# A change to a kernel

A Trainium2 kernel in raw Bass. Each change is traced through the code before it is run; then its result is given, and at the end why.

## The inputs

The reference program's inputs, by name, type and shape:

~~~text
r_user_rep: float32 [512, 512]
r_indices: int32 [512, 50]
L0_rec_item_embeddings: float32 [12500, 512]
L0_rec_W_fuse: float32 [1024, 512]
L0_rec_b_fuse: float32 [512]
L0_rec_W_proj: float32 [512, 12500]
L0_rec_b_proj: float32 [12500]
~~~

## The kernel

This version passes the check below. Parts that the changes do not touch are left out, as marked.

~~~python
from contextlib import ExitStack
import concourse.bass as bass
from concourse import mybir
P = 128
F32 = mybir.dt.float32
F32R = mybir.dt.float32r
I32 = mybir.dt.int32
ALU = mybir.AluOpType
ACT = mybir.ActivationFunctionType
AX_X = mybir.AxisListType.X
TILES = 4
HK = 4
CHUNK = 500
RESIDENT = 8
ROUNDS = 8
UNITS = 7
PASSING = 17
STATIC = PASSING + 1
BASE = STATIC + 1
SORTED = 24
RING = 9
HOME_AT = 8
LAPS_AT = 13
DVE_FIRST = 11
PE_FIRST = PASSING - DVE_FIRST
PE_LAST = 2
AHEAD = 5
TURN_EVERY = RESIDENT + 1
HOME_AFTER = 12
OUT_SLOTS = 3
BIAS_SLOTS = 8
LO_ROW = 32
def retrieval_scores(nc, user_t_in, indices, table, w_fuse, b_fuse, last_item, w_proj, b_proj, out):
    H, B = user_t_in.shape
    K = indices.shape[1] // TILES
    V = table.shape[0]
    CHUNKS = V // CHUNK
    LAST = V - 1
    COLUMNS = SORTED + K
    assert B == TILES * P and H == HK * P and V % CHUNK == 0 and CHUNKS == RESIDENT + 1 + 2 * ROUNDS
    assert BASE < SORTED < K and AHEAD + 2 * (RESIDENT - 2) == PASSING
    user_dram = user_t_in.rearrange("(k p) n -> k p n", p=P)
    wf_dram = w_fuse.rearrange("(s k p) n -> s p k n", s=2, p=P)
# ... lines 44 to 46 left out
    with ExitStack() as ctx:
        def sb(name, shape, dt=F32):
            return ctx.enter_context(nc.sbuf_tensor(name, shape, dt))
        def sem(name):
            return ctx.enter_context(nc.semaphore(name))
        w_hi = sb("w_hi", [P, 2 * UNITS, 2, CHUNK], F32R)
        w_lo = sb("w_lo", [P, 2 * UNITS, 2, CHUNK], F32R)
        w_raw = sb("w_raw", [P, 2, HK, CHUNK])
        f_hi = sb("f_hi", [P, TILES, HK, P], F32R)
        f_lo = sb("f_lo", [P, TILES, HK, P], F32R)
        early = sb("early", [P, 2, HK, 512])
        user_t = early[:, 0, :, 0:B]
        wf_user = early[:, 1, :, 0:H]
        bias = early[:, :, :, :].rearrange("p a k n -> p (a k) n")
        raws = [w_raw[:, 0, :, :], w_raw[:, 1, :, :]] + [
            early[:, a, :, :].rearrange("p k n -> p (k n)")[:, 0:HK * CHUNK].rearrange("p (k n) -> p k n", n=CHUNK)
            for a in range(2)]
        out_sb = sb("out_sb", [P, OUT_SLOTS, CHUNK])
        key_left = sb("key_left", [P, 2, K])
        key_sorted = sb("key_sorted", [P, SORTED])
        mask = sb("mask", [P, TILES, SORTED])
        rows = sb("rows", [P, TILES, COLUMNS + 1], I32)
        lap_row = sb("lap_row", [P, TILES], I32)
        n_inner = sb("n_inner", [P, TILES])
        most = sb("most", [P, TILES])
        over = sb("over", [P, 2, TILES])
        taken = sb("taken", [P, 2, TILES])
        laps_i = sb("laps_i", [1, TILES], I32)
        n_left = sb("n_left", [P, TILES])
        bf_col = sb("bf_col", [P, HK])
        ident = sb("ident", [P, P])
        with ExitStack() as first:
            def fb(name, shape, dt=F32):
                return first.enter_context(nc.sbuf_tensor(name, shape, dt))
            w0_hi = fb("w0_hi", [P, HK, CHUNK], F32R)
            w0_lo = fb("w0_lo", [P, HK, CHUNK], F32R)
            ring = fb("ring", [P, RING, H])
            home = fb("home", [P, H])
            total = fb("total", [P, H])
            last_rows = fb("last_rows", [P, H])
            wf_ret = fb("wf_ret", [P, HK, H])
            ret_t = fb("ret_t", [P, HK, P])
        part_out = sb("part_out", [P, 2, 2, CHUNK])
        kept_sums = sb("kept_sums", [P, 2, 2, CHUNK])
        s_hi = sb("s_hi", [P, 2, 4, 2, P], F32R)
        s_lo = sb("s_lo", [P, 2, 4, 2, P], F32R)
        one_bias = sb("one_bias", [P, 512])
        f_sum = sb("f_sum", [P, 2, HK * P])
        s_sum = sb("s_sum", [P, 4, 2 * P])
        t_sums = sb("t_sums", [P, 2, 2, CHUNK])
        pair_bias = [[t[:, j, 0:CHUNK] for j in range(2)] for t in (
            f_sum, s_sum[:, :, :].rearrange("p (a b) n -> p a (b n)", a=2))]
        pair_out = [part_out[:, 0, :, :], part_out[:, 1, :, :], out_sb[:, 0:2, :]]
        pairs_ps = [ctx.enter_context(nc.psum_tensor(f"pair{i}", [P, 2, 512], F32)) for i in range(4)]
        banks = [pairs_ps[i // 2][:, i % 2, :] for i in range(8)]
        idx = out_sb[:, 0, 0:TILES * K].bitcast(I32)
        key = out_sb[:, 0, TILES * K:2 * TILES * K]
        flags = out_sb[:, 1, 0:TILES * K]
        bias_rows = total[:, 0:CHUNK]
        bias_split = f_lo[:, TILES - 1, :, :].rearrange("p k n -> p (k n)")[:, 0:CHUNK]
        bias_pick = f_hi[:, TILES - 1, 0, 0:RESIDENT]
        kept = ([ret_t[:, k, :] for k in range(HK)] + [out_sb[:, 2, j * P:(j + 1) * P] for j in range(3)]
                + [out_sb[:, 1, CHUNK - P:CHUNK]])
        fused_ps = banks[0:HK]
        total_ps = banks[4]
        wide_ps = banks[5:8]
        first_ps = wide_ps[2]
        single_ps = banks[0:TILES]
        b_ps, c_ps = pairs_ps[0], pairs_ps[1]
        a_ps = pairs_ps[2:4]
        first_idx_landed = sem("first_idx_landed")
        idx_landed = sem("idx_landed")
# ... lines 119 to 127 left out
        bias_landed = [sem(f"bias_landed{s}") for s in range(BIAS_SLOTS)]
        out_stored = [sem(f"out_stored{s}") for s in range(OUT_SLOTS)]
        slot_landed = [sem(f"slot_landed{p}") for p in range(RING)]
        home_landed = [sem(f"home_landed{t}") for t in range(TILES)]
# ... lines 132 to 164 left out
        s_hi_ready = sem("s_hi_ready")
        s_lo_ready = sem("s_lo_ready")
        one_bias_landed = sem("one_bias_landed")
        pair_landed = [[sem(f"pair_landed{x}_{h}") for h in range(2)] for x in range(2 * 2)]
        pair_bias_landed = [[sem(f"pair_bias_landed{i}_{j}") for j in range(2)] for i in range(2)]
        t_summed = sem("t_summed")
        unit_hi = sem("unit_hi")
        unit_lo = sem("unit_lo")
        a_done = sem("a_done")
# ... lines 174 to 178 left out
        sum_kept = sem("sum_kept")
# ... lines 180 to 183 left out
        def raw_of(c):
            return c if c < 4 else c % 2
        def raw_uses(c):
            return 1 if c < 4 else c // 2
        def chunk_unit(of, c, k):
            if c % RESIDENT == 0:
                return (w0_hi, w0_lo)[of][:, k:k + 2, :]
            return (w_hi, w_lo)[of][:, 2 * (c - 1) + k // 2, :, :]
        def chunk_rows(of, c, k):
            if c % RESIDENT == 0:
                return (w0_hi, w0_lo)[of][:, k, :]
            return (w_hi, w_lo)[of][:, 2 * (c - 1) + k // 2, k % 2, :]
        def pair_chunk(i, j):
            return RESIDENT + 1 + 2 * i + j
        def pair_raw(i, j):
            return (2 + j) if i % 2 else (1 - j)
        def b_block(i, k, j):
            return raws[pair_raw(i, j)][:, 2 * k:2 * k + 2, :]
        def unit(of, i, u):
            return (w_hi, w_lo)[of][:, UNITS * (i % 2) + u, :, :]
        B11, T2, B21, T3, T1, T4, B22 = range(UNITS)
        def unit_source(i, u):
            return {B11: b_block(i, 0, 0), B21: b_block(i, 1, 0), B22: b_block(i, 1, 1), T3: b_block(i, 0, 1),
                    T1: t_sums[:, 0, :, :], T2: t_sums[:, 1, :, :], T4: t_sums[:, 1, :, :]}[u]
        def units_made(i, u):
            return UNITS * i + u + 1
        def pair_loads(i):
            return i // 2 + 1
        def place(t, i):
            return (PASSING * t + i) % RING
        def slot_uses(t, i):
            return (PASSING * t + i) // RING + 1
        def last_add(t):
            return PASSING - 1 - PE_LAST if t == 1 else PASSING - 1
        def adds_done(t, i):
            return (0, DVE_FIRST, DVE_FIRST + PASSING - PE_LAST, DVE_FIRST + 2 * PASSING - PE_LAST)[t] + i + 1
        def turn_bank(t):
            return wide_ps[(TURN_EVERY * t - 2) % 3] if t else first_ps
        def group_bank(t, c):
            return wide_ps[(TURN_EVERY * t + c + (c == RESIDENT - 1 and t + 1 < TILES)) % 3]
        def group_of(t, c):
            return TILES * c + t if c >= RESIDENT else RESIDENT * t + c
        def wait_evacuated(engine, g):
            if g < RESIDENT:
                engine.wait_ge(first_evacuated, g + 1)
            else:
                engine.wait_ge(evacuated, g - RESIDENT + 1)
        block = ctx.enter_context(nc.Block())
        @block.sync
        def _(sp):
            def load_chunk(c):
                for h in range(2):
                    if c >= 4:
                        sp.wait_ge(lo_ready, 2 * (c - 4 if c < 6 else c - 2) + h + 1)
                    sp.dma_start(raws[raw_of(c)][:, 2 * h:2 * h + 2, :], w_proj[c, :, 2 * h:2 * h + 2, :])\
                      .then_inc(w_landed[raw_of(c)][h], 16)
            def load_bias(c):
                sp.dma_start(bias[:, c % BIAS_SLOTS:c % BIAS_SLOTS + 1, 0:CHUNK],
                             bp_dram[:, c * CHUNK:(c + 1) * CHUNK].unsqueeze(1).to_broadcast([P, 1, CHUNK]))\
                  .then_inc(bias_landed[c % BIAS_SLOTS], 16)
            def store(t, c):
                g = group_of(t, c)
                wait_evacuated(sp, g)
                sp.dma_start(out_dram[t, :, c * CHUNK:(c + 1) * CHUNK], out_sb[:, g % OUT_SLOTS, :])\
                  .then_inc(out_stored[g % OUT_SLOTS], 16)
            sp.dma_start(idx[:, 0:K], indices[:, 0:K]).then_inc(first_idx_landed, 16)
            for k in range(HK):
# ... lines 251 to 261 left out
            load_chunk(1)
            sp.dma_start(wf_ret[:], wf_dram[1]).then_inc(wf_ret_landed, 16)
            sp.wait_ge(user_fused, 1)
            sp.wait_ge(slot_landed[place(0, PASSING - 1)], 16 * slot_uses(0, PASSING - 1))
            for c in range(2, 6):
                load_chunk(c)
            for c in range(RESIDENT):
                if c < 2:
                    load_chunk(c + 6)
                store(0, c)
                if c == RESIDENT - 3:
                    sp.wait_ge(lo_ready, 8)
                if c >= RESIDENT - 3:
                    for b in range(3 * (c - RESIDENT + 3), min(3 * (c - RESIDENT + 4), BIAS_SLOTS)):
                        load_bias(b)
            def load_pair(i):
                for j in range(2):
                    for k in range(2):
                        sp.dma_start(b_block(i, k, j), w_proj[pair_chunk(i, j), :, 2 * k:2 * k + 2, :])\
                          .then_inc(pair_landed[pair_raw(i, j)][k], 16)
            def load_pair_bias(i):
                for j in range(2):
                    c = pair_chunk(i, j)
                    sp.dma_start(pair_bias[i % 2][j].unsqueeze(1),
                                 bp_dram[:, c * CHUNK:(c + 1) * CHUNK].unsqueeze(1).to_broadcast([P, 1, CHUNK]))\
                      .then_inc(pair_bias_landed[i % 2][j], 16)
            def store_pair(i, n):
                e = 4 * i + n
                half, j = ((0, 0), (1, 1), (1, 0), (0, 1))[n]
                c = pair_chunk(i, j)
                sp.wait_ge(pair_evacuated, e + 1)
                sp.dma_start(out_pairs[half, :, :, c * CHUNK:(c + 1) * CHUNK], pair_out[e % OUT_SLOTS])\
                  .then_inc(pair_stored[e % OUT_SLOTS], 16)
            for c in range(RESIDENT):
                store(1, c)
                if c == 0:
                    load_chunk(RESIDENT)
                if c == 1:
                    sp.wait_ge(lo_ready, 2 * RESIDENT)
                    for k in range(2):
                        sp.dma_start(b_block(0, k, 0), w_proj[pair_chunk(0, 0), :, 2 * k:2 * k + 2, :])\
                          .then_inc(pair_landed[pair_raw(0, 0)][k], 16)
            for c in range(RESIDENT):
                store(2, c)
            sp.wait_ge(f_ready, HK * TILES)
            sp.dma_start(one_bias[:, 0:CHUNK].unsqueeze(1),
                         bp_dram[:, RESIDENT * CHUNK:(RESIDENT + 1) * CHUNK].unsqueeze(1).to_broadcast([P, 1, CHUNK]))\
              .then_inc(one_bias_landed, 16)
            for c in range(RESIDENT):
                store(3, c)
                if c == 1:
                    sp.wait_ge(lo_ready, 2 * (RESIDENT + 1))
                    for k in range(2):
                        sp.dma_start(b_block(0, k, 1), w_proj[pair_chunk(0, 1), :, 2 * k:2 * k + 2, :])\
                          .then_inc(pair_landed[pair_raw(0, 1)][k], 16)
            load_pair(1)
            sp.wait_ge(s_lo_ready, 2)
            load_pair_bias(0)
            load_pair_bias(1)
            for t in range(TILES):
                store(t, RESIDENT)
            for i in range(ROUNDS):
                if i + 2 < ROUNDS:
                    sp.wait_ge(unit_lo, units_made(i, B22))
                    load_pair(i + 2)
                if i:
                    store_pair(i - 1, 2)
                    if i + 1 < ROUNDS and i > 0:
                        load_pair_bias(i + 1)
                    store_pair(i - 1, 3)
                store_pair(i, 0)
                store_pair(i, 1)
            store_pair(ROUNDS - 1, 2)
            for q in range(2):
                sp.wait_ge(last_evacuated, q + 1)
                c = CHUNKS - 1
                sp.dma_start(out_dram[2 * q, :, c * CHUNK:(c + 1) * CHUNK], pair_out[(4 * ROUNDS - 1) % OUT_SLOTS][:, q, :])\
                  .then_inc(last_stored, 16)
            for s in range(OUT_SLOTS):
                sp.wait_ge(out_stored[s], 16 * len(range(s, TILES * (RESIDENT + 1), OUT_SLOTS)))
                sp.wait_ge(pair_stored[s], 16 * len(range(s, 4 * ROUNDS - 1, OUT_SLOTS)))
            sp.wait_ge(last_stored, 32)
        @block.gpsimd
        def _(pool):
            nc.gpsimd.memset(ident[:], 0.0).then_inc(zeroed, 1)
            nc.gpsimd.memset(rows[:, :, COLUMNS:COLUMNS + 1], 0).then_inc(padded, 1)
            nc.gpsimd.memset(total[:], 0.0).then_inc(total_zeroed, 1)
            pool.wait_ge(zeroed, 1)
            nc.gpsimd.affine_select(out=ident[:], in_=ident[:], compare_op=ALU.not_equal, fill=1.0, base=0,
                                    pattern=[[-1, P]], channel_multiplier=1).then_inc(ident_ready, 1)
            def gather(to, column, **how):
                return nc.gpsimd.indirect_dma_start(
                    out=to, out_offset=None, in_=table,
                    in_offset=bass.IndirectOffsetOnAxis(ap=column, axis=0), **how)
            def place_free(t, i):
                q = PASSING * t + i - RING
                if q < 0:
                    return
                u, j = q // PASSING, q % PASSING
                if u == 0 and j == PASSING - 1:
                    pool.wait_ge(ret_turned, 1)
                elif u == 0 and j >= DVE_FIRST:
                    pool.wait_ge(slot_summed, j - DVE_FIRST + 1)
                elif j > last_add(u):
                    pool.wait_ge(ret_turned, u + 1)
                else:
                    pool.wait_ge(added, adds_done(u, j))
            def gather_home(t):
                if t:
                    pool.wait_ge(home_added, t)
                gather(home[:], rows[:, t, 0:1]).then_inc(home_landed[t], 16)
            def more_laps(t):
                if t == 0:
                    pool.wait_ge(laps_ready, 1)
                pool.wait_ge(rest_ready, t + 1)
                laps = pool.value_load(laps_i[0:1, t:t + 1], min_val=2, max_val=COLUMNS - PASSING)
                with pool.Fori(1, laps) as lap:
                    pool.wait_ge(lap_row_set[t], lap)
                    pool.wait_ge(home_landed[t], lap * 16)
                    pool.sem_inc(lap_ready, 1)
                    gather(home[:], lap_row[:, t:t + 1], compute_op=ALU.add).then_inc(home_landed[t], 16)
            for t in range(TILES):
                for i in range(PASSING):
                    if t == 0 and (i == 0 or (i + 1) % 8 == 0):
                        pool.wait_ge(rows_ready, (i + 1) // 8 + 1)
                    elif i == 0:
                        pool.wait_ge(rows_ready, SORTED // 8 + t)
                    if i == HOME_AT:
                        gather_home(t)
                    if i == LAPS_AT:
                        more_laps(t)
                    place_free(t, i)
                    skip = {} if t == 0 and i < RING else {"bounds_check": LAST - 1, "oob_is_err": False}
                    gather(ring[:, place(t, i), :], rows[:, t, i + 1:i + 2], **skip)\
                        .then_inc(slot_landed[place(t, i)], 16)
        @block.scalar
        def _(act):
            for k in range(HK):
                act.dma_start(user_t[:, k, :], user_dram[k]).then_inc(user_landed[k], 16)
            def split_hi(c, halves=(0, 1)):
                for h in halves:
                    act.wait_ge(w_landed[raw_of(c)][h], 16 * raw_uses(c))
                    if c >= RESIDENT and h == 0:
                        act.wait_ge(projected, group_of(TILES - 1, c - RESIDENT) + 1)
                    nc.scalar.copy(chunk_unit(0, c, 2 * h), raws[raw_of(c)][:, 2 * h:2 * h + 2, :])\
                      .then_inc(hi_ready, 1)
            def keep(i):
                nc.scalar.activation(kept[i], ident[:], ACT.Copy, scale=mask[:, 0, DVE_FIRST + i + 1:DVE_FIRST + i + 2])\
                  .then_inc(kept_ready, 1)
            def mean(t):
                act.wait_ge(ret_turned, t + 1)
                if t:
                    act.wait_ge(fused, HK * t)
                for k in range(HK):
                    nc.scalar.mul(ret_t[:, k, :], turn_bank(t)[:, k * P:(k + 1) * P], 1.0 / K).then_inc(ret_ready, 1)
            def fused_hi(t, parts=range(HK)):
                for n in parts:
                    act.wait_ge(fused, HK * t + n + 1)
                    nc.scalar.activation(f_hi[:, t, n, :], fused_ps[n][:, t * P:(t + 1) * P], ACT.Identity,
                                         bias=bf_col[:, n:n + 1]).then_inc(f_hi_ready, 1)
            def keep_last(j):
                act.wait_ge(mask_ready, 2)
                act.wait_ge(fused, HK)
                nc.scalar.activation(ret_t[:, j, :], ident[:], ACT.Copy,
                                     scale=mask[:, 1, last_add(1) + j + 2:last_add(1) + j + 3]).then_inc(kept_ready, 1)
            def evacuate_first(c):
                act.wait_ge(projected, c + 1)
                if c >= OUT_SLOTS:
                    act.wait_ge(out_stored[c % OUT_SLOTS], 16 * (c // OUT_SLOTS))
                nc.scalar.copy(out_sb[:, c % OUT_SLOTS, :], group_bank(0, c)[:, 0:CHUNK]).then_inc(first_evacuated, 1)
            act.wait_ge(ident_ready, 1)
            act.wait_ge(mask_ready, 1)
            for i in range(PE_FIRST):
                keep(i)
            nc.scalar.copy(bias_pick, ident[:, 0:RESIDENT]).then_inc(bias_hi_ready, 1)
            act.wait_ge(bias_hi_ready, 1)
            nc.scalar.copy(bias_pick[LO_ROW:LO_ROW + RESIDENT, :],
                           ident[LO_ROW:LO_ROW + RESIDENT, LO_ROW:LO_ROW + RESIDENT]).then_inc(bias_hi_ready, 1)
            act.wait_ge(bias_rows_landed, 32)
            nc.scalar.copy(bias_split, bias_rows).then_inc(bias_hi_ready, 1)
            split_hi(0)
            split_hi(1)
# ... lines 444 to 464 left out
            def s_hi_of(q):
                act.wait_ge(s_summed, q + 1)
                nc.scalar.copy(s_hi[:, q, :, :, :].rearrange("p a k n -> p (a k n)"),
                               s_sum[:, :, :].rearrange("p a n -> p (a n)")).then_inc(s_hi_ready, 1)
            def unit_hi_of(i, u):
                if u in (B11, B21):
                    act.wait_ge(pair_landed[pair_raw(i, 0)][u == B21], 16 * pair_loads(i))
                elif u == B22:
                    act.wait_ge(pair_landed[pair_raw(i, 1)][1], 16 * pair_loads(i))
                else:
                    act.wait_ge(t_summed, 4 * i + {T1: 1, T2: 2, T3: 3, T4: 4}[u])
                if i == 0:
                    act.wait_ge(projected, group_of(TILES - 1, 1 + u // 2) + 1)
                elif i == 1:
                    act.wait_ge(projected, group_of(TILES - 1, 1 + (UNITS + u) // 2) + 1)
                elif u in (B21,):
                    act.wait_ge(c_done, i - 1)
                elif u in (T1, B22):
                    act.wait_ge(b_done, 2 * (i - 2) + (1 if u == T1 else 2))
                else:
                    act.wait_ge(a_done, 4 * (i - 2) + {B11: 1, T2: 2, T3: 3, T4: 4}[u])
                nc.scalar.copy(unit(0, i, u), unit_source(i, u)).then_inc(unit_hi, 1)
            def keep_sum(i, n):
                act.wait_ge(a_done, 4 * i + n + 1)
                if n == 1 and i:
                    act.wait_ge(pair_evacuated, 4 * (i - 1) + 4)
                elif n == 2:
                    act.wait_ge(pair_evacuated, 4 * i + 1)
                elif n == 0 and i:
                    act.wait_ge(pair_evacuated, 4 * (i - 1) + 2)
                nc.scalar.copy(kept_sums[:, n % 2, :, :], a_ps[i % 2][:, :, 0:CHUNK]).then_inc(sum_kept, 1)
            def seed_b(i):
                act.wait_ge(pair_bias_landed[i % 2][1], 16 * (i // 2 + 1))
                if i:
                    act.wait_ge(pair_evacuated, 4 * (i - 1) + 4)
                else:
                    act.wait_ge(evacuated, TILES * RESIDENT - RESIDENT + 2)
                nc.scalar.copy(b_ps[:, :, 0:CHUNK], pair_bias[i % 2][1].unsqueeze(1).to_broadcast([P, 2, CHUNK]))\
                  .then_inc(b_seeded, 1)
            def seed_c(i):
                act.wait_ge(pair_bias_landed[i % 2][0], 16 * (i // 2 + 1))
                if i:
                    act.wait_ge(pair_evacuated, 4 * (i - 1) + 1)
                else:
                    act.wait_ge(evacuated, TILES * RESIDENT - RESIDENT + 4)
                nc.scalar.copy(c_ps[:, :, 0:CHUNK], pair_bias[i % 2][0].unsqueeze(1).to_broadcast([P, 2, CHUNK]))\
                  .then_inc(c_seeded, 1)
            s_hi_of(0)
            split_hi(RESIDENT)
            unit_hi_of(0, B11)
            s_hi_of(1)
            for u in range(T2, UNITS):
                unit_hi_of(0, u)
            seed_b(0)
            seed_c(0)
            for i in range(ROUNDS):
                more = i + 1 < ROUNDS
                if more:
                    unit_hi_of(i + 1, B11)
                    unit_hi_of(i + 1, T2)
                keep_sum(i, 0)
                if more:
                    unit_hi_of(i + 1, B21)
                    unit_hi_of(i + 1, T3)
                keep_sum(i, 1)
                if i:
                    seed_b(i)
                if more:
                    unit_hi_of(i + 1, T1)
                    unit_hi_of(i + 1, T4)
                keep_sum(i, 2)
                if more:
                    seed_c(i + 1)
                    unit_hi_of(i + 1, B22)
        @block.vector
        def _(dve):
            steps = [0]
            def then(instruction):
                steps[0] += 1
                instruction.then_inc(dve_step, 1)
                dve.wait_ge(dve_step, steps[0])
            def keys(a, b):
                here, raw = key[:, a:b], idx[:, a:b]
                then(nc.vector.tensor_scalar(here, raw, 0.0, float(V), ALU.is_lt, ALU.mult))
                then(nc.vector.scalar_tensor_tensor(here, raw, float(LAST), here, ALU.min, ALU.add))
                then(nc.vector.tensor_scalar(here, here, 0.0, -1.0, ALU.max, ALU.mult))
# ... lines 551 to 573 left out
            def count():
                then(nc.vector.tensor_scalar(flags, key[:], -float(LAST), None, ALU.is_gt))
                nc.vector.tensor_reduce(n_inner[:], flags.rearrange("p (t k) -> p t k", k=K), AX_X, ALU.add)\
                  .then_inc(counted, 1)
            def count_columns():
                dve.wait_ge(counts_moved, 1)
                then(nc.vector.tensor_reduce(most[:], first_ps[:, :].rearrange("a (t p) -> a t p", p=P), AX_X, ALU.max))
                nc.vector.tensor_scalar(over[:, 0, :], most[:], BASE + 0.5, float(SORTED - BASE), ALU.is_gt, ALU.mult)
                then(nc.vector.tensor_scalar(over[:, 1, :], most[:], SORTED + 0.5, float(K), ALU.is_gt, ALU.mult))
                then(nc.vector.scalar_tensor_tensor(most[:], over[:, 0, :], float(BASE), over[:, 1, :],
                                                    ALU.add, ALU.add))
                nc.vector.tensor_scalar(laps_i[:], most[0:1, :], float(PASSING), None, ALU.subtract).then_inc(laps_ready, 1)
            def count_left():
                then(nc.vector.tensor_scalar(taken[:, 0, :], n_inner[:], 1.0, None, ALU.max))
                then(nc.vector.scalar_tensor_tensor(taken[:, 1, :], n_inner[:], float(STATIC), taken[:, 0, :],
                                                    ALU.max, ALU.subtract))
                nc.vector.scalar_tensor_tensor(n_left[:], taken[:, 1, :], float(K), most[:], ALU.add, ALU.subtract)\
                  .then_inc(n_left_ready, 1)
                dve.wait_ge(n_left_ready, 1)
                dve.wait_ge(last_landed, 16)
            def add(t, i):
                here = ring[:, place(t, i), :]
                dve.wait_ge(slot_landed[place(t, i)], 16 * slot_uses(t, i))
                if t == 0 and i == 0:
                    nc.vector.tensor_scalar(total_ps[:], here, mask[:, 0, 1:2], None, ALU.mult).then_inc(added, 1)
                    return
                if i == 0:
                    dve.wait_ge(last_added, t + 1)
                elif t and i == HOME_AFTER + 1:
                    dve.wait_ge(home_added, t + 1)
                else:
                    dve.wait_ge(added, adds_done(t, i - 1))
                if i == last_add(t):
                    dve.wait_ge(ret_turned, t)
                nc.vector.scalar_tensor_tensor(total[:] if i == last_add(t) else total_ps[:], here,
                                               mask[:, t, i + 1:i + 2], total_ps[:], ALU.mult, ALU.add).then_inc(added, 1)
# ... lines 610 to 635 left out
            def split_lo(c, halves=(0, 1)):
                for h in halves:
                    dve.wait_ge(hi_ready, 2 * c + h + 1)
                    raw, hi, lo = raws[raw_of(c)], chunk_unit(0, c, 2 * h), chunk_unit(1, c, 2 * h)
                    step = 1 if c < RESIDENT else 2
                    for k in range(0, 2, step):
                        m = nc.vector.tensor_tensor(lo[:, k:k + step, :], raw[:, 2 * h + k:2 * h + k + step, :],
                                                    hi[:, k:k + step, :].bitcast(F32), ALU.subtract)
                    m.then_inc(lo_ready, 1)
            def bias_lo():
                dve.wait_ge(bias_hi_ready, 3)
                nc.vector.tensor_tensor(bias_split[LO_ROW:LO_ROW + RESIDENT, :], bias_rows[LO_ROW:LO_ROW + RESIDENT, :],
                                        bias_split[LO_ROW:LO_ROW + RESIDENT, :].bitcast(F32), ALU.subtract)\
                  .then_inc(bias_lo_ready, 1)
            def fused_lo(t, parts=range(HK)):
                for n in parts:
                    dve.wait_ge(f_hi_ready, HK * t + n + 1)
                    nc.vector.scalar_tensor_tensor(f_lo[:, t, n, :], fused_ps[n][:, t * P:(t + 1) * P],
                                                   bf_col[:, n:n + 1], f_hi[:, t, n, :].bitcast(F32),
                                                   ALU.add, ALU.subtract).then_inc(f_ready, 1)
            def evacuate(t, c):
                g = group_of(t, c)
                dve.wait_ge(projected, g + 1)
                if g >= OUT_SLOTS:
                    dve.wait_ge(out_stored[g % OUT_SLOTS], 16 * (g // OUT_SLOTS))
                if c < RESIDENT:
                    ps, row = group_bank(t, c), bias[:, c, 0:CHUNK]
                    if t == 1:
                        dve.wait_ge(bias_landed[c], 16)
                else:
                    ps, row = single_ps[t], one_bias[:, 0:CHUNK]
                    if t == 0:
                        dve.wait_ge(one_bias_landed, 16)
                nc.vector.tensor_tensor(out_sb[:, g % OUT_SLOTS, :], ps[:, 0:CHUNK], row, ALU.add).then_inc(evacuated, 1)
            def add_pair(t, i):
                add(t, i)
                add(t, i + 1)
            def s_sums(q):
                if q == 0:
                    dve.wait_ge(f_ready, HK * TILES)
                else:
                    dve.wait_ge(s_lo_ready, q)
                f_of = [[f_sum[:, a, 2 * k * P:2 * (k + 1) * P] for k in range(2)] for a in range(2)]
                nc.vector.tensor_tensor(f_sum[:, :, :].rearrange("p a n -> p (a n)"),
                                        f_hi[:, 2 * q:2 * q + 2, :, :].rearrange("p t k n -> p (t k n)").bitcast(F32),
                                        f_lo[:, 2 * q:2 * q + 2, :, :].rearrange("p t k n -> p (t k n)").bitcast(F32),
                                        ALU.add).then_inc(f_summed, 1)
                dve.wait_ge(f_summed, q + 1)
                nc.vector.tensor_tensor(s_sum[:, 0, :], f_of[1][0], f_of[1][1], ALU.add).then_inc(s_step, 1)
                nc.vector.tensor_tensor(s_sum[:, 2, :], f_of[0][0], f_of[1][0], ALU.subtract)
                dve.wait_ge(s_step, 2 * q + 1)
                nc.vector.tensor_tensor(s_sum[:, 1, :], s_sum[:, 0, :], f_of[0][0], ALU.subtract).then_inc(s_step, 1)
                dve.wait_ge(s_step, 2 * q + 2)
                nc.vector.tensor_tensor(s_sum[:, 3, :], f_of[0][1], s_sum[:, 1, :], ALU.subtract).then_inc(s_summed, 1)
            def s_lo_of(q):
                dve.wait_ge(s_hi_ready, q + 1)
                nc.vector.tensor_tensor(s_lo[:, q, :, :, :].rearrange("p a k n -> p (a k n)"),
                                        s_sum[:, :, :].rearrange("p a n -> p (a n)"),
                                        s_hi[:, q, :, :, :].rearrange("p a k n -> p (a k n)").bitcast(F32),
                                        ALU.subtract).then_inc(s_lo_ready, 1)
            def t_sum(i, n):
                here, there = [t_sums[:, x, :, :] for x in range(2)]
                if n == 1:
                    dve.wait_ge(pair_landed[pair_raw(i, 0)][0], 16 * pair_loads(i))
                    dve.wait_ge(pair_landed[pair_raw(i, 1)][0], 16 * pair_loads(i))
                    if i:
                        dve.wait_ge(unit_lo, units_made(i - 1, T1))
                    m = nc.vector.tensor_tensor(here, b_block(i, 0, 1), b_block(i, 0, 0), ALU.subtract)
                elif n == 2:
                    dve.wait_ge(pair_landed[pair_raw(i, 1)][1], 16 * pair_loads(i))
                    dve.wait_ge(t_summed, 4 * i + 1)
                    if i:
                        dve.wait_ge(unit_lo, units_made(i - 1, T4))
                    m = nc.vector.tensor_tensor(there, b_block(i, 1, 1), here, ALU.subtract)
                elif n == 3:
                    m = nc.vector.tensor_tensor(b_block(i, 0, 1), b_block(i, 1, 1), b_block(i, 0, 1), ALU.subtract)
                else:
                    dve.wait_ge(pair_landed[pair_raw(i, 0)][1], 16 * pair_loads(i))
                    dve.wait_ge(unit_lo, units_made(i, T2))
                    m = nc.vector.tensor_tensor(there, b_block(i, 1, 0), there, ALU.subtract)
                m.then_inc(t_summed, 1)
            def unit_lo_of(i, u):
                dve.wait_ge(unit_hi, units_made(i, u))
                nc.vector.tensor_tensor(unit(1, i, u), unit_source(i, u), unit(0, i, u).bitcast(F32), ALU.subtract)\
                  .then_inc(unit_lo, 1)
            def evacuate_pair(i, n):
                e = 4 * i + n
                if n == 0:
                    dve.wait_ge(c_done, i + 1)
                    dve.wait_ge(sum_kept, 3 * i + 1)
                    ps, with_it = c_ps, kept_sums[:, 0, :, :]
                elif n == 1:
                    dve.wait_ge(b_done, 2 * i + 1)
                    dve.wait_ge(sum_kept, 3 * i + 3)
                    ps, with_it = b_ps, kept_sums[:, 0, :, :]
                elif n == 2:
                    dve.wait_ge(a_done, 4 * i + 4)
                    ps, with_it = a_ps[i % 2], pair_bias[i % 2][0].unsqueeze(1).to_broadcast([P, 2, CHUNK])
                else:
                    dve.wait_ge(b_done, 2 * i + 2)
                    ps, with_it = b_ps, kept_sums[:, 1, :, :]
                if e >= OUT_SLOTS:
                    dve.wait_ge(pair_stored[e % OUT_SLOTS], 16 * (e // OUT_SLOTS))
                elif e == 2:
                    for s in range(2):
                        dve.wait_ge(out_stored[s], 16 * len(range(s, TILES * (RESIDENT + 1), OUT_SLOTS)))
                nc.vector.tensor_tensor(pair_out[e % OUT_SLOTS], ps[:, :, 0:CHUNK], with_it, ALU.add)\
                  .then_inc(pair_evacuated, 1)
            dve.wait_ge(first_idx_landed, 16)
            keys(0, K)
            sort(0)
            dve.wait_ge(idx_landed, 16)
            keys(K, TILES * K)
            count()
            sort(1)
            sort(2)
# ... lines 752 to 781 left out
            for t in range(TILES):
                for c in range(RESIDENT):
                    if t + 1 < TILES and c < RESIDENT - 2:
                        if AHEAD + 2 * c < last_add(t + 1):
                            add_pair(t + 1, AHEAD + 2 * c)
                        if AHEAD + 2 * c + 1 == HOME_AFTER:
                            add_home(t + 1)
                    if t == 0 and c in (0, 1, 2, RESIDENT - 2):
                        split_lo(min(c + 4, RESIDENT - 1))
                    if t + 2 < TILES and c >= RESIDENT - 2:
                        if c == RESIDENT - 2:
                            add_last(t + 2)
                        add_pair(t + 2, 2 * (c - RESIDENT + 2))
                    if c == RESIDENT - 1 and t + 1 < TILES:
                        fused_lo(t + 1)
                    if t == TILES - 1:
# ... lines 798 to 805 left out
                        elif c == 3:
                            unit_lo_of(0, B11)
                            s_lo_of(1)
                        elif c == 5:
                            t_sum(0, 1)
                            t_sum(0, 2)
                        elif c == 6:
                            t_sum(0, 3)
                            unit_lo_of(0, T2)
                        elif c == 7:
                            t_sum(0, 4)
                            unit_lo_of(0, B21)
                    if t:
                        evacuate(t, c)
                if t + 2 < TILES:
                    add(t + 2, 4)
            unit_lo_of(0, T3)
            for t in range(TILES):
                evacuate(t, RESIDENT)
                if t < 3:
                    unit_lo_of(0, T1 + t)
            for i in range(ROUNDS):
                more = i + 1 < ROUNDS
                if more:
                    t_sum(i + 1, 1)
                    t_sum(i + 1, 2)
                if i:
                    evacuate_pair(i - 1, 2)
                if more:
                    unit_lo_of(i + 1, B11)
                    t_sum(i + 1, 3)
                    unit_lo_of(i + 1, T2)
                    t_sum(i + 1, 4)
                if i:
                    evacuate_pair(i - 1, 3)
                if more:
                    unit_lo_of(i + 1, B21)
                    unit_lo_of(i + 1, T3)
                evacuate_pair(i, 0)
                if more:
                    unit_lo_of(i + 1, T1)
                    unit_lo_of(i + 1, T4)
                evacuate_pair(i, 1)
                if more:
                    unit_lo_of(i + 1, B22)
            evacuate_pair(ROUNDS - 1, 2)
            e = 4 * ROUNDS - 1
            dve.wait_ge(pair_stored[e % OUT_SLOTS], 16 * (e // OUT_SLOTS))
            for q in range(2):
                dve.wait_ge(last_done, q + 1)
                nc.vector.tensor_tensor(pair_out[e % OUT_SLOTS][:, q, :], b_ps[:, q, 0:CHUNK], kept_sums[:, 1, q, :],
                                        ALU.add).then_inc(last_evacuated, 1)
        @block.tensor
        def _(pe):
            def user_part(k):
                pe.wait_ge(user_landed[k], 16)
                pe.wait_ge(wf_user_landed[k], 16)
                for n in range(HK):
                    m = nc.tensor.matmul(fused_ps[n][:, :], wf_user[:, k, n * P:(n + 1) * P], user_t[:, k, :],
                                         start=(k == 0), stop=(k == HK - 1))
                return m
            def sum_in(rows_in, taken, first=False, last=False, ps=first_ps):
                for k in range(HK):
                    m = nc.tensor.matmul(ps[:, k * P:(k + 1) * P], rows_in[:, k * P:(k + 1) * P], taken,
                                         start=(first and k == 0), stop=last, skip_group_check=True)
                return m
            def turn_sum(t):
                wait_evacuated(pe, group_of(t - 1, RESIDENT - 4))
                if t == 1:
                    for j in range(PE_LAST):
                        i = last_add(1) + 1 + j
                        pe.wait_ge(kept_ready, PE_FIRST + j + 1)
                        pe.wait_ge(slot_landed[place(1, i)], 16 * slot_uses(1, i))
                        sum_in(ring[:, place(1, i), :], ret_t[:, j, :], first=(j == 0), ps=turn_bank(1))
                    pe.wait_ge(added, adds_done(1, last_add(1)))
                    sum_in(total[:], ident[:], last=True, ps=turn_bank(1)).then_inc(ret_turned, 1)
                    return
                pe.wait_ge(added, adds_done(t, PASSING - 1))
# ... lines 884 to 886 left out
            def fuse(t):
                if t == 0:
                    pe.wait_ge(wf_ret_landed, 16)
                for n in range(HK):
                    for k in range(HK):
                        if n == 0:
                            pe.wait_ge(ret_ready, HK * t + k + 1)
                        m = nc.tensor.matmul(fused_ps[n][:, t * P:(t + 1) * P], wf_ret[:, k, n * P:(n + 1) * P],
                                             ret_t[:, k, :], start=False, stop=(k == HK - 1), skip_group_check=True)
                    m.then_inc(fused, 1)
            def project(t, c, ps, first=False, halfway=None, begun=False):
                for k in range(HK):
                    if (begun or c == RESIDENT and t == 0) and k % 2 == 0:
                        pe.wait_ge(lo_ready, 2 * c + k // 2 + 1)
                    if first:
                        pe.wait_ge(f_ready, HK * t + k + 1)
                    if halfway is not None and k == HK // 2:
                        turn_sum(halfway)
                    hi, lo = chunk_rows(0, c, k), chunk_rows(1, c, k)
                    for f, w, begin in ((f_hi, hi, k == 0 and not begun), (f_hi, lo, False), (f_lo, hi, False)):
                        m = nc.tensor.matmul(ps[:, 0:CHUNK], f[:, t, k, :], w, start=begin,
                                             stop=(f is f_lo and k == HK - 1))
                m.then_inc(projected, 1)
            def project_resident(t, c, halfway=None):
                g = group_of(t, c)
                if c == RESIDENT - 1 and t + 1 < TILES or t and c == 0:
                    wait_evacuated(pe, g - 2)
                elif g >= 3:
                    wait_evacuated(pe, g - 3)
                if g == 0:
                    pe.wait_ge(bias_lo_ready, 1)
                if t == 0:
                    nc.tensor.matmul(group_bank(t, c)[:, 0:CHUNK],
                                     bias_pick[:, c:c + 1].to_broadcast([P, P]),
                                     bias_split, start=True, stop=False)
                project(t, c, group_bank(t, c), first=(c == 0), halfway=halfway, begun=(t == 0))
            def sum_slot(i):
                pe.wait_ge(kept_ready, i - DVE_FIRST + 1)
                pe.wait_ge(slot_landed[place(0, i)], 16 * slot_uses(0, i))
                return sum_in(ring[:, place(0, i), :], kept[i - DVE_FIRST], first=(i == DVE_FIRST), last=(i == PASSING - 1))
# ... lines 927 to 935 left out
            user_part(3).then_inc(user_fused, 1)
            pe.wait_ge(laps_ready, 1)
            for i in range(DVE_FIRST, PASSING):
                if i == PASSING - 1:
                    pe.wait_ge(home_added, 1)
                    sum_in(total[:], ident[:])
                m = sum_slot(i)
                m.then_inc(slot_summed if i < PASSING - 1 else ret_turned, 1)
            fuse(0)
            for t in range(TILES):
                for c in range(RESIDENT):
                    halfway = t + 1 if c == RESIDENT - 2 and t + 1 < TILES else None
                    project_resident(t, c, halfway)
                    if halfway is not None:
                        fuse(halfway)
            for t in range(TILES):
                project(t, RESIDENT, single_ps[t])
            def block_product(i, u, ps, rows_of, start=False, stop=False, pairs=range(2)):
                pe.wait_ge(unit_lo, units_made(i, u))
                for q in pairs:
                    for k in range(2):
                        f, f_rest = rows_of(q, k)
                        hi, lo = unit(0, i, u)[:, k, :], unit(1, i, u)[:, k, :]
                        nc.tensor.matmul(ps[:, q, 0:CHUNK], f, hi, start=start and k == 0, stop=False,
                                         skip_group_check=True)
                        nc.tensor.matmul(ps[:, q, 0:CHUNK], f, lo, start=False, stop=False, skip_group_check=True)
                        m = nc.tensor.matmul(ps[:, q, 0:CHUNK], f_rest, hi, start=False, stop=stop and k == 1,
                                             skip_group_check=True)
                return m
            def f_rows(half, k0):
                return lambda q, k: (f_hi[:, 2 * q + half, k0 + k, :], f_lo[:, 2 * q + half, k0 + k, :])
            def s_rows(n):
                return lambda q, k: (s_hi[:, q, n, k, :], s_lo[:, q, n, k, :])
            pe.wait_ge(evacuated, TILES * RESIDENT - RESIDENT)
            for i in range(ROUNDS):
                a = a_ps[i % 2]
                if i >= 2:
                    pe.wait_ge(pair_evacuated, 4 * (i - 2) + 3)
                block_product(i, B11, a, f_rows(0, 0), start=True).then_inc(a_done, 1)
                if i:
                    pe.wait_ge(pair_evacuated, 4 * (i - 1) + 2)
                    block_product(i - 1, B22, b_ps, s_rows(3), stop=True).then_inc(b_done, 1)
                else:
                    pe.wait_ge(s_lo_ready, 2)
                pe.wait_ge(sum_kept, 3 * i + 1)
                block_product(i, T2, a, s_rows(1)).then_inc(a_done, 1)
                pe.wait_ge(c_seeded, i + 1)
                block_product(i, B21, c_ps, f_rows(0, 2), stop=True).then_inc(c_done, 1)
                pe.wait_ge(sum_kept, 3 * i + 2)
                block_product(i, T3, a, s_rows(2)).then_inc(a_done, 1)
                pe.wait_ge(b_seeded, i + 1)
                block_product(i, T1, b_ps, s_rows(0)).then_inc(b_done, 1)
                pe.wait_ge(sum_kept, 3 * i + 3)
                block_product(i, T4, a, f_rows(1, 2), stop=True).then_inc(a_done, 1)
            pe.wait_ge(pair_evacuated, 4 * (ROUNDS - 1) + 2)
            for q in range(2):
                block_product(ROUNDS - 1, B22, b_ps, s_rows(3), stop=True, pairs=(q,)).then_inc(last_done, 1)
def kernel(**inputs):
    import numpy as np
    import concourse.bacc as bacc
    from concourse.bass_utils import run_bass_kernel_spmd
    nc = bacc.Bacc("TRN2", target_bir_lowering=False, num_devices=1, dynamic_dma_scratch_size=8192)
    user, indices, table, w_fuse, b_fuse, w_proj, b_proj = (np.asarray(inputs[name]) for name in (
        "r_user_rep", "r_indices", "L0_rec_item_embeddings", "L0_rec_W_fuse", "L0_rec_b_fuse", "L0_rec_W_proj",
        "L0_rec_b_proj"))
    laid = {
# ... lines 1002 to 1006 left out
        "last_item": table[-1:],
        "w_proj": w_proj.reshape(HK, P, -1, CHUNK).transpose(2, 1, 0, 3),
        "b_proj": b_proj,
    }
    arrays, args = {}, []
    for name, a in laid.items():
        arrays[name] = np.ascontiguousarray(a)
        args.append(nc.dram_tensor(name, a.shape, mybir.dt.from_np(a.dtype), kind="ExternalInput").ap())
    shape = (user.shape[0], w_proj.shape[1])
    args.append(nc.dram_tensor("logits", shape, F32, kind="ExternalOutput").ap())
    retrieval_scores(nc, *args)
# ... lines 1018 to 1020 left out
~~~

## The check

Each version is built for the chip and then run in the instruction-level simulator with its race detector on. The run must end, and the outputs must be finite and agree with the reference within bounds. A version can fail by a data race, a semaphore race, a deadlock, NaN or inf, wrong values, a read of memory that it has not written, or a refusal by the build. The simulator fills memory that was never written with NaN and refuses most reads of bytes that still belong to an earlier tile. The race detector takes semaphore waits and drains, with what follows from them, as order. Queue order serves between TensorE's matmuls and transposes, except in the row-tile case below; on another engine it does not order a compute instruction's write after an earlier compute instruction's read, whatever the distance. It also counts as data races, when nothing orders them, two engines on one PSUM bank and 32-partition quadrant, reads included; two matmuls from different row tiles of one tiling mode into one bank and quadrant; and two Pool instructions in which different Q7 cores both read or both write the same 16 partitions, the cores being counted from each operand's start partition. A wait on an engine's compute instruction covers its earlier compute instructions. Most reads of SBUF or PSUM bytes last written under another tensor's name are refused, padding included.

## Change 1, to the kernel above

~~~diff
--- before.py
+++ after.py
@@ -87,15 +87,17 @@
             wf_ret = fb("wf_ret", [P, HK, H])
             ret_t = fb("ret_t", [P, HK, P])
         part_out = sb("part_out", [P, 2, 2, CHUNK])
-        kept_sums = sb("kept_sums", [P, 2, 2, CHUNK])
+        odd_sum = sb("odd_sum", [P, 2, CHUNK])
+        odd_bias = sb("odd_bias", [P, 2, CHUNK])
         s_hi = sb("s_hi", [P, 2, 4, 2, P], F32R)
         s_lo = sb("s_lo", [P, 2, 4, 2, P], F32R)
         one_bias = sb("one_bias", [P, 512])
         f_sum = sb("f_sum", [P, 2, HK * P])
         s_sum = sb("s_sum", [P, 4, 2 * P])
         t_sums = sb("t_sums", [P, 2, 2, CHUNK])
+        kept_sums = [f_sum[:, :, 0:CHUNK], odd_sum[:, :, :]]
         pair_bias = [[t[:, j, 0:CHUNK] for j in range(2)] for t in (
-            f_sum, s_sum[:, :, :].rearrange("p (a b) n -> p a (b n)", a=2))]
+            s_sum[:, :, :].rearrange("p (a b) n -> p a (b n)", a=2), odd_bias)]
         pair_out = [part_out[:, 0, :, :], part_out[:, 1, :, :], out_sb[:, 0:2, :]]
         pairs_ps = [ctx.enter_context(nc.psum_tensor(f"pair{i}", [P, 2, 512], F32)) for i in range(4)]
         banks = [pairs_ps[i // 2][:, i % 2, :] for i in range(8)]
@@ -274,11 +276,13 @@
                 if c >= RESIDENT - 3:
                     for b in range(3 * (c - RESIDENT + 3), min(3 * (c - RESIDENT + 4), BIAS_SLOTS)):
                         load_bias(b)
+            def load_block(i, k, j):
+                sp.dma_start(b_block(i, k, j), w_proj[pair_chunk(i, j), :, 2 * k:2 * k + 2, :])\
+                  .then_inc(pair_landed[pair_raw(i, j)][k], 16)
             def load_pair(i):
                 for j in range(2):
                     for k in range(2):
-                        sp.dma_start(b_block(i, k, j), w_proj[pair_chunk(i, j), :, 2 * k:2 * k + 2, :])\
-                          .then_inc(pair_landed[pair_raw(i, j)][k], 16)
+                        load_block(i, k, j)
             def load_pair_bias(i):
                 for j in range(2):
                     c = pair_chunk(i, j)
@@ -299,8 +303,7 @@
                 if c == 1:
                     sp.wait_ge(lo_ready, 2 * RESIDENT)
                     for k in range(2):
-                        sp.dma_start(b_block(0, k, 0), w_proj[pair_chunk(0, 0), :, 2 * k:2 * k + 2, :])\
-                          .then_inc(pair_landed[pair_raw(0, 0)][k], 16)
+                        load_block(0, k, 0)
             for c in range(RESIDENT):
                 store(2, c)
             sp.wait_ge(f_ready, HK * TILES)
@@ -312,14 +315,21 @@
                 if c == 1:
                     sp.wait_ge(lo_ready, 2 * (RESIDENT + 1))
                     for k in range(2):
-                        sp.dma_start(b_block(0, k, 1), w_proj[pair_chunk(0, 1), :, 2 * k:2 * k + 2, :])\
-                          .then_inc(pair_landed[pair_raw(0, 1)][k], 16)
-            load_pair(1)
-            sp.wait_ge(s_lo_ready, 2)
-            load_pair_bias(0)
-            load_pair_bias(1)
+                        load_block(0, k, 1)
+                if c == 3:
+                    load_block(1, 0, 0)
+                if c == 4:
+                    sp.wait_ge(s_lo_ready, 2)
+                    load_pair_bias(0)
+                if c == 5:
+                    load_block(1, 0, 1)
+                if c == 7:
+                    load_block(1, 1, 1)
             for t in range(TILES):
                 store(t, RESIDENT)
+                if t == 0:
+                    load_block(1, 1, 0)
+            load_pair_bias(1)
             for i in range(ROUNDS):
                 if i + 2 < ROUNDS:
                     sp.wait_ge(unit_lo, units_made(i, B22))
@@ -492,7 +502,7 @@
                     act.wait_ge(pair_evacuated, 4 * i + 1)
                 elif n == 0 and i:
                     act.wait_ge(pair_evacuated, 4 * (i - 1) + 2)
-                nc.scalar.copy(kept_sums[:, n % 2, :, :], a_ps[i % 2][:, :, 0:CHUNK]).then_inc(sum_kept, 1)
+                nc.scalar.copy(kept_sums[n % 2], a_ps[i % 2][:, :, 0:CHUNK]).then_inc(sum_kept, 1)
             def seed_b(i):
                 act.wait_ge(pair_bias_landed[i % 2][1], 16 * (i // 2 + 1))
                 if i:
@@ -516,13 +526,17 @@
             for u in range(T2, UNITS):
                 unit_hi_of(0, u)
             seed_b(0)
+            unit_hi_of(1, B11)
+            keep_sum(0, 0)
             seed_c(0)
+            unit_hi_of(1, T2)
             for i in range(ROUNDS):
                 more = i + 1 < ROUNDS
-                if more:
-                    unit_hi_of(i + 1, B11)
-                    unit_hi_of(i + 1, T2)
-                keep_sum(i, 0)
+                if i:
+                    if more:
+                        unit_hi_of(i + 1, B11)
+                        unit_hi_of(i + 1, T2)
+                    keep_sum(i, 0)
                 if more:
                     unit_hi_of(i + 1, B21)
                     unit_hi_of(i + 1, T3)
@@ -723,17 +737,17 @@
                 if n == 0:
                     dve.wait_ge(c_done, i + 1)
                     dve.wait_ge(sum_kept, 3 * i + 1)
-                    ps, with_it = c_ps, kept_sums[:, 0, :, :]
+                    ps, with_it = c_ps, kept_sums[0]
                 elif n == 1:
                     dve.wait_ge(b_done, 2 * i + 1)
                     dve.wait_ge(sum_kept, 3 * i + 3)
-                    ps, with_it = b_ps, kept_sums[:, 0, :, :]
+                    ps, with_it = b_ps, kept_sums[0]
                 elif n == 2:
                     dve.wait_ge(a_done, 4 * i + 4)
                     ps, with_it = a_ps[i % 2], pair_bias[i % 2][0].unsqueeze(1).to_broadcast([P, 2, CHUNK])
                 else:
                     dve.wait_ge(b_done, 2 * i + 2)
-                    ps, with_it = b_ps, kept_sums[:, 1, :, :]
+                    ps, with_it = b_ps, kept_sums[1]
                 if e >= OUT_SLOTS:
                     dve.wait_ge(pair_stored[e % OUT_SLOTS], 16 * (e // OUT_SLOTS))
                 elif e == 2:
@@ -821,12 +835,15 @@
                     add(t + 2, 4)
             unit_lo_of(0, T3)
             for t in range(TILES):
+                if t == TILES - 1:
+                    t_sum(1, 1)
                 evacuate(t, RESIDENT)
                 if t < 3:
                     unit_lo_of(0, T1 + t)
+            t_sum(1, 2)
             for i in range(ROUNDS):
                 more = i + 1 < ROUNDS
-                if more:
+                if more and i:
                     t_sum(i + 1, 1)
                     t_sum(i + 1, 2)
                 if i:
@@ -853,7 +870,7 @@
             dve.wait_ge(pair_stored[e % OUT_SLOTS], 16 * (e // OUT_SLOTS))
             for q in range(2):
                 dve.wait_ge(last_done, q + 1)
-                nc.vector.tensor_tensor(pair_out[e % OUT_SLOTS][:, q, :], b_ps[:, q, 0:CHUNK], kept_sums[:, 1, q, :],
+                nc.vector.tensor_tensor(pair_out[e % OUT_SLOTS][:, q, :], b_ps[:, q, 0:CHUNK], kept_sums[1][:, q, :],
                                         ALU.add).then_inc(last_evacuated, 1)
         @block.tensor
         def _(pe):
@@ -948,7 +965,7 @@
                     project_resident(t, c, halfway)
                     if halfway is not None:
                         fuse(halfway)
-            for t in range(TILES):
+            for t in range(TILES - 1):
                 project(t, RESIDENT, single_ps[t])
             def block_product(i, u, ps, rows_of, start=False, stop=False, pairs=range(2)):
                 pe.wait_ge(unit_lo, units_made(i, u))
@@ -976,6 +993,7 @@
                     pe.wait_ge(pair_evacuated, 4 * (i - 1) + 2)
                     block_product(i - 1, B22, b_ps, s_rows(3), stop=True).then_inc(b_done, 1)
                 else:
+                    project(TILES - 1, RESIDENT, single_ps[TILES - 1])
                     pe.wait_ge(s_lo_ready, 2)
                 pe.wait_ge(sum_kept, 3 * i + 1)
                 block_product(i, T2, a, s_rows(1)).then_inc(a_done, 1)
~~~

### Trace

1. The hunks, in order.
 - Tensors: `kept_sums` [P,2,2,500] goes; `odd_sum` and `odd_bias` [P,2,500] come. `kept_sums[0]` is `f_sum[:, :, 0:CHUNK]` and `kept_sums[1]` is `odd_sum`. `pair_bias[0]` moves to `s_sum`, `pair_bias[1]` to `odd_bias`.
 - SP: `load_block` factored out; round 1's four blocks and `load_pair_bias(0)` move among the stores of t=3 and chunk 8, and `load_pair_bias(1)` behind them.
 - ACT: `keep_sum` indexing; `unit_hi_of(1, B11)`, `keep_sum(0, 0)`, `seed_c(0)`, `unit_hi_of(1, T2)` reordered.
 - DVE: `evacuate_pair` operands; `t_sum(1, 1)` and `t_sum(1, 2)` hoisted; the final add's index.
 - PE: `project(3, 8)` moves behind round 0's B11 product.

2. Space and layout. 8000 bytes per partition leave and 4000 + 4000 arrive, so the total and later offsets are unchanged. `first` closes before `part_out`, so these tensors reuse its bytes if the stack hands them out again in order: `part_out` over `w0_hi`, `odd_sum` and `odd_bias` over the halves of `w0_lo`. Chunk 8 still uses w0, since `c % RESIDENT == 0`. Question: can either write precede the last w0 read, now that `project(3, 8)` is later?
 - `odd_bias` is first written by `load_pair_bias(1)`, after `store(3, RESIDENT)`. That store waits for evacuated 28 (group 35), and DVE's evacuation waits for projected 36. All w0 reads are done.
 - `odd_sum` is first written by `keep_sum(0, 1)` after `a_done` 2, the T2 product, which PE issues after `project(3, 8)`. A wait on an engine's compute instruction covers its earlier compute instructions.
 - `part_out` is first written after `c_done` 1, later still. All three are ordered.

3. `f_sum` as `kept_sums[0]`. Its last old reader is s_sums(1), whose final `s_sum[:, 3, :]` instruction increments `s_summed`. ACT waits for `s_summed` 2 in `s_hi_of(1)`, before `keep_sum(0, 0)`. The earlier `s_sum[:, 2, :]` read, without an increment, is covered too. `evacuate_pair` reads exactly the 2 × 500 columns ACT wrote, under the name `f_sum`. Reuse: `keep_sum(i, 2)` waits for pair_evacuated 4i+1, and `keep_sum(i+1, 0)` for 4i+2, after evacuation n=1. Both `kept_sums` entries are three-dimensional views whose shape matches the PSUM slice.

4. `s_sum` as `pair_bias[0]`. The rearrangement gives [P,2,512], so `t[:, j, 0:CHUNK]` lies inside. `load_pair_bias(0)` follows `sp.wait_ge(s_lo_ready, 2)`: `s_lo_of(1)` read `s_sum` and had waited for ACT's read through `s_hi_ready` 2. It is refilled by `load_pair_bias(2)` only after `store_pair(0, 2)`, hence after `evacuate_pair(0, 2)`, which waits for `a_done` 4. PE reached that product past `c_seeded` 1 and `b_seeded` 1, so every reader is finished.

5. Round 1 blocks over `bias`. `pair_raw(1, 0)` = 2 and `pair_raw(1, 1)` = 3, the halves of `early`. In elements of a half, bias slots occupy 0–499, 512–1011, 1024–1523, 1536–2035; block k=0 is 0–999 and k=1 is 1000–1999.
 - `load_block(1, 0, 0)` touches slots 0 and 1, after store(3,3): evacuated through c=3.
 - `load_block(1, 0, 1)` touches slots 4 and 5, after store(3,5).
 - `load_block(1, 1, 1)` touches slots 5, 6, 7, after store(3,7).
 - `load_block(1, 1, 0)` touches slots 1, 2, 3, after store(0,8).
 The t=3 evacuations are the last bias readers; each load follows those it overwrites. Each `pair_landed` semaphore gets one 16; its next increment, `load_pair(3)`, follows unit_lo 14, by when ACT and DVE have passed their waits for 16. No wait can be met by a wrong increment.

6. Does SP's wait at c=4 close a cycle? DVE runs `s_lo_of(1)` at t=3, c=3, before `evacuate(3, 3)`, and store(3,4) needs a later evacuation. The wait is already met there. The s_sums calls are in lines left out but unchanged.

7. DVE's hoisted sums. The chunk 8 loop gives unit_lo T1, T4, B22 at t=0, 1, 2, so unit_lo is 7 before `t_sum(1, 1)`. It needs 5, and pair_landed[2][0] and [3][0] at 16, both issued by SP before chunk 8's stores. `t_sums[:, 0]` was last read by T1's hi and lo copies, covered by unit_lo 5. `t_sum(1, 2)` waits for pair_landed[3][1], t_summed 5 and unit_lo 6; T4 is the last reader of the other half. `if more and i` removes exactly this pair from trip i=0. `t_sum(1, 3)` then overwrites `b_block(1, 0, 1)`, whose reader `t_sum(1, 1)` was waited for by t_summed 5. T3's ACT copy waits for t_summed 7, so the counts agree.

8. ACT's order against PE and DVE. Round 0's seven hi copies come first, then `seed_b(0)` (evacuated 26), B11 of round 1 as unit_hi 8, `keep_sum(0, 0)`, `seed_c(0)` (evacuated 28), T2 as unit_hi 9. Question: can PE's `project(3, 8)` be held by something that needs it?
 - PE runs three projections, waits for evacuated 24, runs B11 on unit_lo 1, then `project(3, 8)`, which has no wait at t=3. None of these needs ACT's later work.
 - projected 36 lets DVE pass `evacuate(3, RESIDENT)`, then `t_sum(1, 2)`; ACT's `seed_c(0)` and T2 follow.
 - PE's T2 product needs sum_kept 1, after `seed_b(0)`, which needs evacuated 26 and the round 0 bias issued at c=4. B21 then needs c_seeded 1.
 - DVE's unit_lo 8 and 9 need unit_hi 8 and 9. Later copies B21 and T3 precede `keep_sum(0, 1)`, which waits only for `a_done` 2. No cycle.
 `unit_hi_of(1, B11)` writes w_hi slot 7, chunk 4, after projected 29; T2 writes slot 8, chunk 5, after projected 30. Both have been read out.

9. PSUM. a_ps[0] is banks 4 and 5; `project(3, 8)` is bank 3. While it runs, `keep_sum(0, 0)` may read 4 and 5, `seed_b(0)` writes 0 and 1 after their evacuations, and DVE uses bank 2. No shared bank. `seed_c(0)` writes 2 and 3 only after evacuated 28. PE next writes 4 and 5 after sum_kept 1. The Trainium skill's PSUM page says ScalarE writes do not change the has_written bits and a matmul without `first_mm` adds where they are set. Chunk 8's projections set bank 0–3 columns 0–499 on all quadrants, bank 3's before the B21 product, so the seeds are added to.

10. Tail: SP's loads, the final `kept_sums[1][:, q, :]` and `projected`'s count of 36 stay consistent; `load_pair(2)` waits for unit_lo 7 and writes raws 0 and 1, not round 1's.

11. Nothing stays open. The riskiest new access is the `odd_bias` load over bytes of `w0_lo`, closed by `store(3, RESIDENT)`'s wait ahead of `load_pair_bias(1)`; next are the block loads over `bias`, closed by the stores they follow. The forecast is a pass.

Verdict before the run: it passes the check (chance of passing: 90 in 100).

### Result

The version passed the check. It also gave the right result on a Trainium2 chip.

## Why change 1 passed

A near version failed with a data race:

~~~text
RaceCondition: Single-core race (core 0)
WRITE(kept_sums) without proper synchronization with prior op READ(w0_lo) which is PE instruction #574, but this WRITE is only synchronized with PE instructions through #572.
Prior Instruction I-2779 :  PE Matmult out=[dt.float32@pair1_set+512:[[1024, 128], [1, 500]]] in=[dt.float32r@w0_lo_set:[[2000, 128], [1, 500]], dt.float32r@f_hi_set+1536:[[2048, 128], [1, 128]]] start_tensor_calc=False stop_tensor_calc=False tile_size=(128, 128) tile_position=(0, 0) 
[cut]
~~~

From that version to this one (the hunks that bear on the fault; 3 others are left out):

~~~diff
--- before.py
+++ after.py
@@ -88,5 +88,6 @@
             ret_t = fb("ret_t", [P, HK, P])
         part_out = sb("part_out", [P, 2, 2, CHUNK])
-        kept_sums = sb("kept_sums", [P, 2, 2, CHUNK])
+        odd_sum = sb("odd_sum", [P, 2, CHUNK])
+        odd_bias = sb("odd_bias", [P, 2, CHUNK])
         s_hi = sb("s_hi", [P, 2, 4, 2, P], F32R)
         s_lo = sb("s_lo", [P, 2, 4, 2, P], F32R)
@@ -95,6 +96,7 @@
         s_sum = sb("s_sum", [P, 4, 2 * P])
         t_sums = sb("t_sums", [P, 2, 2, CHUNK])
+        kept_sums = [f_sum[:, :, 0:CHUNK], odd_sum[:, :, :]]
         pair_bias = [[t[:, j, 0:CHUNK] for j in range(2)] for t in (
-            f_sum, s_sum[:, :, :].rearrange("p (a b) n -> p a (b n)", a=2))]
+            s_sum[:, :, :].rearrange("p (a b) n -> p a (b n)", a=2), odd_bias)]
         pair_out = [part_out[:, 0, :, :], part_out[:, 1, :, :], out_sb[:, 0:2, :]]
         pairs_ps = [ctx.enter_context(nc.psum_tensor(f"pair{i}", [P, 2, 512], F32)) for i in range(4)]
@@ -501,5 +503,5 @@
                 elif n == 0 and i:
                     act.wait_ge(pair_evacuated, 4 * (i - 1) + 2)
-                nc.scalar.copy(kept_sums[:, n % 2, :, :], a_ps[i % 2][:, :, 0:CHUNK]).then_inc(sum_kept, 1)
+                nc.scalar.copy(kept_sums[n % 2], a_ps[i % 2][:, :, 0:CHUNK]).then_inc(sum_kept, 1)
             def seed_b(i):
                 act.wait_ge(pair_bias_landed[i % 2][1], 16 * (i // 2 + 1))
~~~

The most exposed place is the memory that `w0_hi` and `w0_lo` give up. Chunk 8 is read from them, because `if c % RESIDENT == 0` returns them, and the change moves `project(TILES - 1, RESIDENT, single_ps[TILES - 1])` behind round 0's B11 product. ACT's `keep_sum(0, 0)` waits only for `a_done` 1, which that B11 product raises. So it may run while PE still reads w0 for that projection.

The near version kept `kept_sums = sb("kept_sums", [P, 2, 2, CHUNK])`, and its message names a WRITE(kept_sums) against a PE read of `w0_lo` into `pair1_set+512`, which is bank 3, t=3. The write was ordered with PE only through #572, the read is #574; the write is likely `keep_sum(0, 0)`.

Here `kept_sums = [f_sum[:, :, 0:CHUNK], odd_sum[:, :, :]]` puts the first sum in `f_sum`, whose old readers end before `s_summed` 2, awaited in `s_hi_of(1)`. The half over the old bytes, `odd_sum`, is first written by `keep_sum(0, 1)` after `a_done` 2; the T2 product comes after the projection. `odd_bias` is loaded only after `store(3, RESIDENT)`, hence after projected 36. The rule, from the check and the message: a write over bytes another engine reads needs a wait covering that read.

The trace in hindsight. The forecast was right. Step 2 decided it with step 3: `odd_sum` waits for `a_done` 2, and `f_sum` is free by `s_summed` 2. The near version's message confirms that the bytes of the old tensor overlap `w0_lo`, which step 2 made conditional on the stack handing them out again. Step 5 holds in "Each `pair_landed` semaphore gets one 16; its next increment, `load_pair(3)`, follows unit_lo 14, by when ACT and DVE have passed their waits for 16" only for the semaphores of raws 2 and 3, to which it was applied: the four of raws 0 and 1 are next raised by `load_pair(2)` after unit_lo 7. For round 1 its numbers hold: units_made(1, B22) = 14. Step 6 rested partly on left-out calls of `s_sums`. The pass settles that doubt.

To carry over. When a projection is moved behind another product, check each tensor that reuses the bytes of its weights: the first write must be ordered, by its engine's own wait or through another engine's wait, after a semaphore raised by PE at the end of that projection or later, not only after one raised by the product now ahead of it.
